# A change to a kernel

A Trainium2 kernel in raw Bass. Each change is traced through the code before it is run; then its result is given, and at the end why.

## The kernel

This version passes the check below. Parts that the changes do not touch are left out, as marked.

~~~python
from contextlib import ExitStack
import math
import numpy as np
import concourse.bass as bass
from concourse import mybir
class Batch:
    def __init__(self, n, pair, par, base=0):
        self.n, self.pair, self.par, self.base = n, pair, par, base
        self.row = n - base
    def plus(self, d):
        return Batch(self.n + d, self.pair + (self.par + d) // 2, (self.par + d) % 2, self.base)
class Steps:
    def __init__(self, *names):
        self.names = names
    def after(self, batch, name):
        return batch.n * len(self.names) + (self.names.index(name) + 1)
    def after_row(self, batch, name):
        return batch.row * len(self.names) + (self.names.index(name) + 1)
def whole(n, base=0):
    return Batch(base + n, (base + n) // 2, n % 2, base)
def flamingo_block(nc, x, ctxT, maskT, g_xattn, g_ffn, wqT, bq, wkT, bk, wvT, bv, woT, bo,
# ... lines 22 to 25 left out
    NB, S, H = x.shape
    T = ctxT.shape[2]
    F = w1T.shape[1]
    P = 128
    KT = H // P
    HD = 16
    QR = 32
    NQ = P // QR
    NG = NB * S // P
    RING = 2 * P
    NPR = KT * NQ
    PW = 2 * S
    NT = -(-T // P)
    TT = -(-T // NT)
    TL = [min(TT, T - n * TT) for n in range(NT)]
    NCH = 3
    TPC = NT // NCH
    CW = TPC * TT
    CL = [sum(TL[TPC * u:TPC * (u + 1)]) for u in range(NCH)]
    STEPS = 2
# ... lines 46 to 48 left out
    NSC = 2
    NE = 6
    VISIT = 4
    NKS = 2
    LAG = 2
    ITEM = 4
    FH = F // 2
    FT = -(-F // P)
    FL = F - (FT - 1) * P
    EPS = 1e-5
    QMAX = 127.0
    MAGIC = 12582912.0
    CLIP = 50.0
# ... lines 62 to 67 stand in the diff
    with es:
        def sb(name, shape, dt=f32):
            return es.enter_context(nc.sbuf_tensor(name, shape, dt))
        def bank(name):
            return es.enter_context(nc.psum_tensor(name, [P, 512], f32))
        def sem(name):
            return es.enter_context(nc.semaphore(name))
        identf, identb = sb("identf", [P, P]), sb("identb", [P, P], bf16)
        ones = sb("ones", [P, P])
# ... lines 77 to 79 left out
        wv_hi, wv_lo = sb("wv_hi", [P, KT, H], f32r), sb("wv_lo", [P, KT, H], f32r)
        bq_c, bk_c, bv_c = sb("bq_c", [P, KT]), sb("bk_c", [P, KT]), sb("bv_c", [P, KT])
        scal_row = sb("scal_row", [1, 4])
        tanh_row = sb("tanh_row", [1, 4])
        scal = sb("scal", [P, 4])
        gamma_t, beta_t, bo_t = sb("gamma_t", [P, H]), sb("beta_t", [P, H]), sb("bo_t", [P, H])
        w12q = sb("w12q", [P, KT, 2 * F], bf16)
# ... lines 87 to 91 left out
        watch = sb("watch", [P, NB, 8])
# ... lines 93 to 98 left out
        xn = sb("xn", [S, H])
        stat, mv = sb("stat", [S, 6]), sb("mv", [S, 2])
        x_ve, x_rstd = sb("x_ve", [S, 1]), sb("x_rstd", [S, 1])
        minus_half = sb("minus_half", [P, 1])
        xnT = sb("xnT", [P, KT, S])
# ... lines 104 to 116 stand in the diff
        zt, pT, oT = sb("zt", [P, KT, S]), sb("pT", [P, KT, S]), sb("oT", [P, KT, RING])
        zs = zt
        dl = sb("dl", [P, H])
        dstat, dmv = sb("dstat", [P, 6]), sb("dmv", [P, 2])
        d_ve, d_rstd, d_r = sb("d_ve", [P, 1]), sb("d_rstd", [P, 1]), sb("d_r", [P, 1])
        dn_p, x1 = sb("dn", [P, H]), sb("x1", [P, H])
        dn = dn_p[:, :]
        x2n, x2r = dl, dn
        x2q = sb("x2q", [P, H], bf16)
# ... lines 126 to 132 left out
        wv = e_sb[5][:, 0:KT * H].rearrange("p (k n) -> p k n", k=KT)
        bv_rep = dn_p[:, 0:KT * P].rearrange("p (k n) -> p k n", k=KT)
        gb_row, bo_row = e_sb[5][0:1, KT * H:KT * H + 2 * H], y_out[0:1, :]
        bv_row = dl[0:1, :]
        w1s = [th[:, :], gs[:, :]]
        w2s = [us[:, :], w3q[:, :, :].rearrange("p k n -> p (k n)").bitcast(f32)[:, 0:F]]
        w3s = care[:, 0:FT * H]
        m_in = hi_all[:, :, :].bitcast(i32)
        sc = [es.enter_context(nc.psum_tensor(f"sc{i}", [P, 2, 512], f32)) for i in range(NSC)]
        cb = [bank(f"cb{i}") for i in range(2)]
        mb = bank("mb")
        pvb = bank("pvb")
        mb16 = mb[:, :].bitcast(bf16)
        s_wk, s_wq, s_wv = sem("s_wk"), sem("s_wq"), sem("s_wv")
        s_bias, s_gates, s_rows = sem("s_bias"), sem("s_gates"), sem("s_rows")
        s_w, s_mask = sem("s_w"), sem("s_mask")
        s_setp, s_setv = sem("s_setp"), sem("s_setv")
        s_seta, s_sett = sem("s_seta"), sem("s_sett")
        waited, waited_pool, waited_sp = sem("waited"), sem("waited_pool"), sem("waited_sp")
# ... lines 152 to 157 stand in the diff
        pool_res, dve_att = sem("pool_res"), sem("dve_att")
        odd_known, care_known = sem("odd_known"), sem("care_known")
        care_c, care_k, care_v = sem("care_c"), sem("care_k"), sem("care_v")
        care_x, care_q, care_d, care_y = sem("care_x"), sem("care_q"), sem("care_d"), sem("care_y")
        sc_ready, exp_done = sem("sc_ready"), sem("exp_done")
        clip_done, pv_done = sem("clip_done"), sem("pv_done")
        pe_ctx, pe_x, pe_post = sem("pe_ctx"), sem("pe_x"), sem("pe_post")
        split_done, k_lo_done = sem("split_done"), sem("k_lo_done")
        k_hi_done, v_done, act_post = sem("k_hi_done"), sem("v_done"), sem("act_post")
        dve_x, dve_post = sem("dve_x"), sem("dve_post")
        act_x, result_done = sem("act_x"), sem("result_done")
        pool_x, pool_post = sem("pool_x"), sem("pool_post")
        CLEAN = ("gt", "lt", "pos", "nan", "put_gt", "put_lt")
        SPLIT = Steps(*(f"{p}{u}" for u in range(NCH) for p in ("hi", "lo")))
        CTX = Steps(*(f"{w}{u}{i}" for u in range(NCH) for w in ("k", "v") for i in range(2)))
        KE = Steps(*(f"{u}{o}" for u in range(NCH) for o in range(KT)))
# ... lines 174 to 188 stand in the diff
        GUARD_C = Steps(*(f"{u}{k}{i}{c}" for u in range(NCH) for k in range(KT) for i in range(len(pieces))
                          for c in CLEAN))
        GUARD_K = Steps(*(f"{u}{o}{i}{c}" for u in range(NCH) for o in range(KT) for i in range(len(pieces))
                          for c in ("sum", *CLEAN, "hi", "lo")))
        GUARD_V = Steps(*(f"{n}{a}{c}" for n in range(NT) for a in range(2) for c in ("sum", *CLEAN, "less")))
        GUARD_X = Steps("norm", *CLEAN)
        GUARD_Q = Steps(*(f"{k}{c}" for k in range(KT) for c in CLEAN))
# ... lines 196 to 202 stand in the diff
            before = 3 * b.pair + (3 * b.par + u) // 2
# ... lines 204 to 209 stand in the diff
                return None
            return whole(g, NG if b.base else 0)
        def res_count(g):
            return 16 * (g.row // 2 + 1 + ((NG + 1 - g.row % 2) // 2 if g.base else 0))
        def ring(row, count):
            start = row % RING
            first = min(count, RING - start)
            return [(0, slice(start, start + first))] + ([(first, slice(0, count - first))] if first < count else [])
        x_rows, out_rows = x.rearrange("b s h -> (b s) h"), out.rearrange("b s h -> (b s) h")
        def st_slot(b, u):
            return (NCH * b.par + u) % NKS
        SETV = {}
# ... lines 222 to 238 left out
        def _(sp):
            def load_x(b):
                sp.dma_start(x_in[b.par][:, :], x[bass.ds(b.row, 1), :, :].rearrange("o s h -> (o s) h")
                             ).then_inc(x_loaded[b.par], 16)
            def load_c(b, u):
                slot, _n = c_slot(b, u)
# ... lines 245 to 251 stand in the diff
                    ob, ou = (b, u - NKS) if u >= NKS else (b.plus(-1), u - NKS + NCH)
# ... lines 253 to 261 stand in the diff
                sp.wait_ge(result_done, g.n + 1)
                sp.dma_start(out_rows[P * g.row:P * (g.row + 1), :], y_out[:, :]).then_inc(stored, 16)
            def load_res(g):
                if g.row >= 2:
                    sp.wait_ge(dve_post, D_V.after(g.plus(-2), "x1"))
                elif g.base:
                    sp.wait_ge(dve_post, D_V.after(whole(NG - 1), "x1"))
                sp.dma_start(x_res[g.par][:, :], x_rows[P * g.row:P * (g.row + 1), :]).then_inc(res_loaded[g.par], 16)
            load_x(whole(0))
            sp.dma_start(wk, wkT.rearrange("(k p) n -> p k n", p=P)).then_inc(s_wk, 16)
            load_c(whole(0), 0)
            load_c(whole(0), 1)
# ... lines 274 to 293 stand in the diff
                if full_group(b):
                    load_res(full_group(b))
                if nxt:
                    sp.wait_ge(split_done, SPLIT.after(b.plus(1), "lo0"))
# ... lines 298 to 304 stand in the diff
                if nxt:
                    stack_k(b.plus(1), 0)
                if nxt2:
                    sp.wait_ge(split_done, SPLIT.after(b.plus(1), "lo2"))
                    load_c(b.plus(2), 1)
            def passes(base):
                if base:
                    load_x(whole(0, base))
                    load_c(whole(0, base), 0)
                    load_c(whole(0, base), 1)
# ... lines 315 to 321 stand in the diff
                load_c(whole(1, base), 1)
# ... lines 323 to 329 stand in the diff
                sp.wait_ge(stored, 16 * (last.n + 1))
            passes(0)
            again(sp, passes)
        @block.gpsimd
        def _(pool):
            nc.gpsimd.memset(hi_all[:, NT - 1, :], 0.0)
            nc.gpsimd.memset(w3s[:, (FT - 1) * H:FT * H], 0.0).then_inc(s_setp, 1)
# ... lines 337 to 339 left out
            nc.gpsimd.memset(minus_half[:, :], -0.5).then_inc(s_setp, 1)
            pool.wait_ge(s_setp, SETP["fill"])
# ... lines 342 to 349 stand in the diff
                pool.wait_ge(s_setv, SETV["hi_all"])
                if b.n >= 2:
                    pool.wait_ge(clip_done, TILE.after(b.plus(-2), NT - 1))
                nc.gpsimd.tensor_copy(hi_b[b.par][:, :],
# ... lines 354 to 363 stand in the diff
                if not g.base and g.row == 0:
                    pool.wait_ge(s_setv, SETV["beta"])
                alone()
# ... lines 367 to 385 stand in the diff
                nc.gpsimd.tensor_tensor(tiny[:, 4:5], tiny[:, 3:4], k_tanh[:, :], ALU.mult).then_inc(pool_post, 1)
                pool.wait_ge(pool_post, D_P.after(b, "ct"))
                alone()
                nc.gpsimd.tensor_scalar(tiny[:, 5:6], tiny[:, 4:5], tiny[:, 3:4], wmean[:, 1:2], ALU.mult, ALU.mult
                                        ).then_inc(pool_post, 1)
            def stack_q(b):
                pool.wait_ge(dve_x, X_V.after(b, "lo"))
                alone()
# ... lines 394 to 402 stand in the diff
                    if n == 3:
                        if nxt:
# ... lines 405 to 410 stand in the diff
                        ffn_factors(gd)
                    if n == 8 and nxt:
                        stack_q(b.plus(1))
                    if n == 11 and full_group(b):
                        residual(full_group(b))
                    if n == 11 and nxt2:
                        x_rstd_of(b.plus(2))
            def passes(base):
                if base:
# ... lines 420 to 427 stand in the diff
                for n in range(NB - 2):
                    batch(whole(n, base), True)
# ... lines 430 to 435 left out
            passes(0)
            again(pool, passes)
# ... lines 438 to 462 stand in the diff
                act.wait_ge(sc_ready, SCORE.after(b, q))
                if k == 0 and not (isinstance(b.n, int) and b.n == 0 and n < NE):
                    act.wait_ge(pv_done, TILE.after(b, n) - NE)
                nc.scalar.activation(e_sb[e_slot(b, n)][0:TL[n], k * SW:(k + 1) * SW].rearrange("p (o c) -> p o c", o=2),
                                     sc[q % NSC][0:TL[n], :, 0:2 * PW],
                                     ACT.Exp, scale=HD ** -0.5).then_inc(exp_done, 1)
            def k_head(b, u, o):
                slot, n = c_slot(b, u)
                act.wait_ge(pe_ctx, CTX.after(b, f"k{u}{o}"))
# ... lines 472 to 478 stand in the diff
                n = TPC * u + 2 * i
                act.wait_ge(pe_ctx, CTX.after(b, f"v{u}{i}"))
# ... lines 481 to 528 left out
            def batch(b, own, nxt):
                c, gd, ge = b.plus(1), full_group(b.plus(-1)), full_group(b.plus(-2))
                for n in range(NT):
                    if n < ITEM + 1 and own:
                        ctx_item(b, n - (ITEM + 1) + NT)
                    if n >= ITEM + 1 and nxt:
                        ctx_item(c, n - (ITEM + 1))
                    exps(b, n, 0)
                    if ge and n == 1:
                        h_turned(ge)
                    if nxt and n == 4:
                        x_turned(c)
                    if nxt and n == 5:
                        x_query(c)
                    if gd and n == 7:
                        x2_turned(gd)
                    if gd and n in (9, 10):
# ... lines 546 to 564 stand in the diff
                batch(e, True, False)
                last = full_group(e)
# ... lines 567 to 575 left out
        def _(dve):
            done = []
            def sv(name, ins):
                done.append(name)
                ins.then_inc(s_setv, 1)
# ... lines 581 to 583 left out
            def alone():
                dve.sem_inc(waited, 1)
# ... lines 586 to 635 left out
            def k_rest(b, u, o):
                slot, n = c_slot(b, u)
                w = CL[u]
                dve.wait_ge(k_hi_done, KE.after(b, f"{u}{o}"))
                if b.base:
                    for i, p in enumerate(pieces):
                        cols = slice(p.start, min(p.stop, w))
                        t = g_k[:, 0:cols.stop - cols.start]
                        hi, lo = k_hi[slot][:, o, cols], k_lo[slot][:, o, cols]
                        V.tensor_scalar(t, cb[o][:, cols], bk_c[:, o:o + 1], None, ALU.add).then_inc(care_k, 1)
                        dve.wait_ge(care_k, GUARD_K.after_row(b, f"{u}{o}{i}sum"))
                        guard(t, care_k, GUARD_K, b, f"{u}{o}{i}")
                        V.tensor_copy(hi, t).then_inc(care_k, 1)
                        dve.wait_ge(care_k, GUARD_K.after_row(b, f"{u}{o}{i}hi"))
                        V.tensor_tensor(lo, t, hi.bitcast(f32), ALU.subtract).then_inc(care_k, 1)
                        dve.wait_ge(care_k, GUARD_K.after_row(b, f"{u}{o}{i}lo"))
                    dve.sem_inc(k_lo_done, 1)
                    return
                V.scalar_tensor_tensor(k_lo[slot][:, o, 0:w], cb[o][:, 0:w], bk_c[:, o:o + 1],
                                       k_hi[slot][:, o, 0:w].bitcast(f32), ALU.add, ALU.subtract,
                                       accum_out=watched(b, KT * u + o)).then_inc(k_lo_done, 1)
# ... lines 657 to 662 left out
            def xv(ins):
                ins.then_inc(dve_x, 1)
            def x_wait(b, name):
                dve.wait_ge(dve_x, X_V.after(b, name))
            def x_stats(b):
                xi = x_in[b.par]
                dve.wait_ge(x_loaded[b.par], 16 * (b.pair + 1))
                xv(V.bn_stats(stat[:, :], xi[:, :]))
            def x_aggr(b):
# ... lines 672 to 677 stand in the diff
                if b.base:
                    norm.then_inc(care_x, 1)
                    dve.wait_ge(care_x, GUARD_X.after_row(b, "norm"))
                    guard(xn[:, :], care_x, GUARD_X, b, "")
                    dve.sem_inc(dve_x, 1)
                else:
                    xv(norm)
            def q_head(b):
                dve.wait_ge(act_x, X_A.after(b, "bd11"))
                if not (isinstance(b.n, int) and b.n < 1):
                    pb = b.plus(-1)
                    dve.wait_ge(q_stacked[pb.par], 16 * 3 * NQ * (pb.pair + 1))
                if b.base:
                    for k in range(KT):
                        guard(bd[:, k, :, :].rearrange("p a s -> p (a s)"), care_q, GUARD_Q, b, f"{k}")
                xv(V.tensor_copy(bd_hi[:, :, :, :], bd[:, :, :, :]))
            def q_rest(b):
                x_wait(b, "hi")
                lo, q, hi = (t[:, :, :, :].rearrange("p k a s -> p (k a s)") for t in (bd_lo, bd, bd_hi))
                if b.base:
                    xv(V.tensor_tensor(lo, q, hi.bitcast(f32), ALU.subtract))
                else:
                    xv(V.scalar_tensor_tensor(lo, q, 0.0, hi.bitcast(f32), ALU.add, ALU.subtract,
                                              accum_out=watched(b, KT * NCH)))
            def dv(ins):
                ins.then_inc(dve_post, 1)
            def d_wait(b, name):
                dve.wait_ge(dve_post, D_V.after(b, name))
# ... lines 706 to 741 left out
            def delta_stats(b):
                d_wait(b, "dl")
                dv(V.bn_stats(dstat[:, :], dl[:, :]))
            def delta_aggr(b):
# ... lines 746 to 753 stand in the diff
                dve.wait_ge(pool_res, b.n + 1)
                d_wait(b, "dg")
                dv(V.scalar_tensor_tensor(x1[:, :], dn, d_r[:, :], x_res[b.par][:, :], ALU.mult, ALU.add))
            def x1_stats(b):
                d_wait(b, "x1")
                dv(V.bn_stats(dstat[:, :], x1[:, :]))
            def x1_aggr(b):
# ... lines 761 to 766 stand in the diff
            def x2_max(b):
                d_wait(b, "x2n")
                dv(V.tensor_reduce(tiny[:, 0:1], x2n[:, :], AX.X, ALU.max, apply_absolute_value=True))
            def x2_scale(b):
                d_wait(b, "amax")
# ... lines 772 to 804 left out
            def result(b):
# ... lines 806 to 810 left out
                if b.base:
# ... lines 812 to 814 left out
                    V.tensor_scalar(y_out[:, :], y_out[:, :], tiny[:, 11:12], None, ALU.add).then_inc(result_done, 1)
                else:
                    y.then_inc(result_done, 1)
            def batch(b, nxt, prev, nxt2=True, own=True):
# ... lines 819 to 824 stand in the diff
                        k_rest(b, NCH - 1, n - (ITEM - 3))
                    if nxt and n > ITEM and (n - ITEM - 1) % 4 < 2:
# ... lines 827 to 846 left out
                    if b.base:
                        w = n - (ITEM + 1) + (0 if n > ITEM else NT)
                        if w % 4 >= 2 and (nxt if n > ITEM else own):
                            v_guard(c if n > ITEM else b, w // 4, w % 4 - 2)
# ... lines 851 to 865 stand in the diff
                    if prev:
# ... lines 867 to 909 left out
            dve.wait_ge(s_gates, 16 * 3)
            sv("rs", V.tensor_scalar(tanh_row[:, 2:3], scal_row[:, 2:3], 0.0, 0.3, ALU.max, ALU.min))
# ... lines 912 to 927 stand in the diff
            split_head(b0, 2)
            k_rest(b0, 1, 0)
# ... lines 930 to 936 left out
            def means():
                dve.wait_ge(s_sett, 2)
                sv("mean", V.tensor_reduce(wmean[:, :], mb[:, 0:6].rearrange("p (w k) -> p w k", k=2), AX.X, ALU.add))
                sw("mean")
                sv("mclip", V.tensor_scalar(wmean[:, :], wmean[:, :], 1.0 / (H * F), 1e-5, ALU.mult, ALU.max))
                sw("mclip")
                sv("recip", V.reciprocal(wscale[:, :], wmean[:, :]))
                sv("kt", V.tensor_scalar(k_tanh[:, :], wmean[:, 0:1], 0.5, None, ALU.mult))
                sv("ky", V.tensor_scalar(k_y[:, :], wmean[:, 2:3], scal[:, 1:2], None, ALU.mult))
                sw("recip")
            def w12_scaled(i, k):
# ... lines 948 to 1027 left out
        def _(pe):
            T_ = nc.tensor
            def setup_rows():
# ... lines 1031 to 1037 left out
                for k in range(KT):
                    last = T_.matmul(sc[0][:, 1, 0:H], bv_rep[:, k, :], wo[:, k, :], start=False, stop=k == KT - 1)
# ... lines 1040 to 1051 stand in the diff
                    pe.wait_ge(exp_done, SCORE.after(b, q) - NSC)
                t0 = (n % TPC) * TT
# ... lines 1054 to 1061 stand in the diff
                    pe.wait_ge(clip_done, TILE.after(b, n))
                    if n % 2 == 0:
                        pe.wait_ge(v_done, VE.after(b, f"{n // TPC}{(n % TPC) // 2}"))
                        if b.base:
                            pe.wait_ge(care_v, GUARD_V.after_row(b, f"{n + 1}1less"))
                    if n == 0 and not first_batch:
                        pe.wait_ge(dve_att, A_V.after(b.plus(-1), "z1"))
                e = e_sb[e_slot(b, n)]
                for a in range(2):
                    for j in range(NQ):
                        pr = half * NQ + j
                        col = half * PW + a * S
                        last = T_.matmul(pvb[QR * j:QR * (j + 1), col:col + S],
                                         v_sb[0:TL[n], n, pr, 2 * a:2 * a + 2, :].rearrange("p x d -> p (x d)"),
                                         e[0:TL[n], pr * PW + a * S:pr * PW + (a + 1) * S],
                                         start=(n == 0 and half == 0 and a == 0), stop=(n == NT - 1),
                                         skip_group_check=True)
                if half == 1:
                    last.then_inc(pv_done, 1)
            def k_item(b, u, o, half):
                slot, n = c_slot(b, u)
# ... lines 1083 to 1097 left out
            def v_item(b, u, i, half):
# ... lines 1099 to 1102 left out
                t0 = (2 * i + half) * TT
# ... lines 1104 to 1116 left out
            def x_turn(b, user, older):
                pe.wait_ge(dve_x, X_V.after(b, "xn"))
                if user:
# ... lines 1120 to 1126 stand in the diff
                last.then_inc(pe_x, 1)
            def x_query(b):
                pe.wait_ge(act_x, X_A.after(b, "xnT"))
# ... lines 1130 to 1175 left out
            def batch(b, own, nxt, prev):
                c, d = b.plus(1), b.plus(-1)
                gd, ge = full_group(d), full_group(b.plus(-2))
                first = not prev
                for n in range(NT):
# ... lines 1181 to 1187 left out
                    def attend():
                        if has_pv:
                            for pb, pn in group:
                                pv(pb, pn, 0, first)
# ... lines 1192 to 1198 stand in the diff
                    if nxt:
# ... lines 1200 to 1203 left out
                    if gd:
                        if n == 3:
                            delta(gd, d)
                        if n == 7:
                            if nxt:
                                pe.wait_ge(act_x, X_A.after(c, "bd11"))
                            x2_turn(gd)
                        if n == 8:
                            up(gd, 0, 0)
# ... lines 1213 to 1227 stand in the diff
            for w in range(NT - ITEM):
                if w == 2:
                    setup_rows()
                    pe.wait_ge(s_setv, SETV["wv_lo"])
# ... lines 1232 to 1234 left out
            def passes(base):
# ... lines 1236 to 1242 left out
                for n in range(NB - 1):
                    batch(whole(n, base), True, True, n > 0)
# ... lines 1245 to 1263 stand in the diff
            again(pe, passes)
_INS = ['x', 'ctxT', 'maskT', 'g_xattn', 'g_ffn', 'wqT', 'bq', 'wkT', 'bk', 'wvT', 'bv', 'woT', 'bo',
# ... lines 1266 to 1291 left out
~~~

## The check

Each version is built for the chip and then run in the instruction-level simulator with its race detector on. The run must end, and the outputs must be finite and agree with the reference within bounds. A version can fail by a data race, a semaphore race, a deadlock, NaN or inf, wrong values, a read of memory that it has not written, or a refusal by the build. The simulator fills memory that was never written with NaN and refuses most reads of bytes that still belong to an earlier tile.

## Change 1, to the kernel above

~~~diff
--- before.py
+++ after.py
@@ -62,6 +62,7 @@
     E_LO, E_HI = float(np.exp(-CLIP)), float(np.exp(CLIP))
     FMAX = float(np.finfo(np.float32).max)
     INF_TO = 10000.0
+    PREPARED = [(0, 5), (0, 9), (1, 1)]
     assert NB * S % P == 0 and 2 * NT % NE == 0 and (STEPS * NT) % NSC == 0 and NB % 2 == 0 and NB >= 8
     assert all(c % 2 == 0 for c in CL) and STEPS * SW == EW
     es = ExitStack()
@@ -104,13 +105,13 @@
         bqm = sb("bqm", [P, KT, 2])
         bd = sb("bd", [P, KT, 2, S])
         bd_hi, bd_lo = sb("bd_hi", [P, KT, 2, S], f32r), sb("bd_lo", [P, KT, 2, S], f32r)
-        q_st = [sb(f"q_st{i}", [3 * QR, KT, NQ, PW], f32r) for i in range(2)]
+        q_st = [sb(f"q_st{i}", [3 * QR, NQ, KT, PW], f32r) for i in range(2)]
         c_in = [sb(f"c_in{i}", [P, KT, CW]) for i in range(2)]
         c_hi = [sb(f"c_hi{i}", [P, KT, CW], f32r) for i in range(2)]
         c_lo = [sb(f"c_lo{i}", [P, KT, CW], f32r) for i in range(2)]
         k_hi = [sb(f"k_hi{i}", [P, KT, CW], f32r) for i in range(2)]
         k_lo = [sb(f"k_lo{i}", [P, KT, CW], f32r) for i in range(2)]
-        k_st = [sb(f"k_st{i}", [3 * QR, KT, NQ, CW], f32r) for i in range(NKS)]
+        k_st = [sb(f"k_st{i}", [3 * QR, NQ, KT, CW], f32r) for i in range(NKS)]
         v_sb = sb("v_sb", [TT, NT, NPR, 4, HD])
         hi_b = [sb(f"hi_b{i}", [TT, NT]) for i in range(2)]
         e_sb = [sb(f"e_sb{i}", [P, EW]) for i in range(NE)]
@@ -152,6 +153,7 @@
         x_loaded = [sem(f"x_loaded{i}") for i in range(2)]
         c_loaded = [sem(f"c_loaded{i}") for i in range(2)]
         q_stacked = [sem(f"q_stacked{i}") for i in range(2)]
+        k_stacked_last = sem("k_stacked_last")
         k_stacked = [sem(f"k_stacked{u}") for u in range(NCH)]
         stored = sem("stored")
         res_loaded = [sem(f"res_loaded{i}") for i in range(2)]
@@ -174,15 +176,15 @@
         VE = Steps(*(f"{u}{i}" for u in range(NCH) for i in range(2)))
         TILE = Steps(*range(NT))
         SCORE = Steps(*range(NT * STEPS))
-        X_V = Steps("stats", "aggr", "xn", "hi", "lo")
+        X_V = Steps("stats", "aggr", "var", "xn", "hi", "lo")
         X_A = Steps("xnT", *(f"bd{k}{a}" for k in range(KT) for a in range(2)))
-        X_P = Steps("var", "rstd", "mask")
+        X_P = Steps("rstd", "mask")
         X_T = Steps("xT", "q")
         A_V = Steps("p0", "z0", "p1", "z1", "zs", "rz", "oT")
-        D_V = Steps("dl", "stats", "aggr", "dg", "x1", "stats2", "aggr2",
-                    "x2n", "amax", "ainv", "as", "round", "x2q",
+        D_V = Steps("dl", "stats", "aggr", "var", "dg", "x1", "stats2", "aggr2",
+                    "var2", "x2n", "amax", "ainv", "as", "round", "x2q",
                     "ha0", "hb0", "ha1", "hb1", "hmax", "hinv", "hs", "hround", "hq", "cy")
-        D_P = Steps("var", "rstd", "r", "var2", "rstd2", "ct", "cu")
+        D_P = Steps("r", "rstd2", "ct", "cu")
         D_T = Steps("delta", "x2T", "g0", "u0", "g1", "u1", "hT", "y")
         D_A = Steps("x2T", "t0", "g0", "u0", "t1", "g1", "u1", "hT")
         pieces = [slice(a, min(a + H, CW)) for a in range(0, CW, H)]
@@ -196,7 +198,7 @@
         GUARD_D = Steps("sum", *CLEAN)
         GUARD_Y = Steps("y", "nan")
         SETP = {name: i + 1 for i, name in enumerate(("zero", "fill", "identf", "identb", "rest"))}
-        SETA = {name: i + 1 for i, name in enumerate(("wv_hi", "tanh", "bvb0", "bvb1", "abs0", "abs1", "abs2", "abs3",
+        SETA = {name: i + 1 for i, name in enumerate(("tanh", "bvb0", "bvb1", "wv_hi", "abs0", "abs1", "abs2", "abs3",
                                                       "abs4", "abs5"))}
         def c_slot(b, u):
             g = b.plus(u)
@@ -204,6 +206,9 @@
             return g.par, before
         def e_slot(b, n):
             return (NT * b.par + n) % NE
+        def stacked_count(b, u):
+            own = b.base or isinstance(b.n, int) and b.n == NB - 1
+            return 16 * 3 * NQ * (b.n + 1) - (16 * 3 * (NQ - NQ // 2) if own and u == NCH - 1 else 0)
         def full_group(b):
             g = S * (b.row + 1) // P - 1
             if b.row < 0 or g < S * b.row // P:
@@ -245,7 +250,7 @@
                 src = ctxT[bass.ds(b.row, 1), :, u * CW:u * CW + CL[u]]
                 sp.dma_start(c_in[slot][:, :, 0:CL[u]], src.rearrange("o (k p) t -> p (o k) t", p=P)
                              ).then_inc(c_loaded[slot], 16)
-            def stack_k(b, u):
+            def stack_k(b, u, quads=range(NQ)):
                 slot, _n = c_slot(b, u)
                 sp.wait_ge(k_lo_done, KE.after(b, f"{u}{KT - 1}"))
                 if not (isinstance(b.n, int) and b.n == 0 and u < NKS):
@@ -253,9 +258,9 @@
                     if b.base:
                         sp.sem_inc(waited_sp, 1)
                     sp.wait_ge(sc_ready, SCORE.after(ob, STEPS * TPC * (ou + 1) - 1))
-                for j in range(NQ):
+                for j in quads:
                     for part, src in enumerate((k_hi, k_hi, k_lo)):
-                        sp.dma_start(k_st[st_slot(b, u)][QR * part:QR * (part + 1), :, j, 0:CL[u]].bitcast(f32),
+                        sp.dma_start(k_st[st_slot(b, u)][QR * part:QR * (part + 1), j, :, 0:CL[u]].bitcast(f32),
                                      src[slot][QR * j:QR * (j + 1), :, 0:CL[u]].bitcast(f32)
                                      ).then_inc(k_stacked[u], 16)
             def store(g):
@@ -274,20 +279,25 @@
             for dst, src in ((gb_row[:, 0:H], gamma), (gb_row[:, H:2 * H], beta), (bo_row, bo), (bv_row, bv)):
                 sp.dma_start(dst, src.rearrange("(o n) -> o n", o=1)).then_inc(s_rows, 16)
             sp.dma_start(wo[:, :, :], woT.rearrange("(k p) n -> p k n", p=P)).then_inc(s_rows, 16)
-            for k in range(KT):
-                sp.dma_start(w1s[k], w1T[k * P:(k + 1) * P, :]).then_inc(s_w, 16)
-            for k in range(KT):
-                sp.dma_start(w2s[k], w2T[k * P:(k + 1) * P, :]).then_inc(s_w, 16)
-            sp.wait_ge(s_setp, SETP["zero"])
-            w3v = w3s.rearrange("p (k n) -> p k n", k=FT)
-            sp.dma_start(w3v[:, 0:FT - 1, :], w3T[0:(FT - 1) * P, :].rearrange("(k p) n -> p k n", p=P)).then_inc(s_w, 16)
-            sp.dma_start(w3v[0:FL, FT - 1, :], w3T[(FT - 1) * P:F, :]).then_inc(s_w, 16)
-            sp.dma_start(m_in[:, 0:NT - 1, :], maskT[0:(NT - 1) * TT, :].rearrange("(n p) b -> p n b", p=TT)
-                         ).then_inc(s_mask, 16)
-            sp.dma_start(m_in[0:TL[-1], NT - 1, :], maskT[(NT - 1) * TT:T, :]).then_inc(s_mask, 16)
-            def batch(b, own, nxt, nxt2):
+            def load_mask():
+                sp.wait_ge(s_setp, SETP["zero"])
+                sp.dma_start(m_in[:, 0:NT - 1, :], maskT[0:(NT - 1) * TT, :].rearrange("(n p) b -> p n b", p=TT)
+                             ).then_inc(s_mask, 16)
+                sp.dma_start(m_in[0:TL[-1], NT - 1, :], maskT[(NT - 1) * TT:T, :]).then_inc(s_mask, 16)
+            def load_first_weights():
+                for k in range(KT):
+                    sp.dma_start(w1s[k], w1T[k * P:(k + 1) * P, :]).then_inc(s_w, 16)
+                for k in range(KT):
+                    sp.dma_start(w2s[k], w2T[k * P:(k + 1) * P, :]).then_inc(s_w, 16)
+            def load_third_weights():
+                w3v = w3s.rearrange("p (k n) -> p k n", k=FT)
+                sp.dma_start(w3v[:, 0:FT - 1, :], w3T[0:(FT - 1) * P, :].rearrange("(k p) n -> p k n", p=P)).then_inc(s_w, 16)
+                sp.dma_start(w3v[0:FL, FT - 1, :], w3T[(FT - 1) * P:F, :]).then_inc(s_w, 16)
+            def batch(b, own, nxt, nxt2, last_quads=range(NQ)):
                 if own:
                     stack_k(b, 1)
+                if not b.base and b.row == 0:
+                    load_first_weights()
                 if nxt2:
                     sp.wait_ge(dve_x, X_V.after(b, "xn"))
                     load_x(b.plus(2))
@@ -298,7 +308,9 @@
                     load_c(b.plus(1), 2)
                 if full_group(b.plus(-2)):
                     store(full_group(b.plus(-2)))
-                stack_k(b, 2)
+                stack_k(b, 2, last_quads)
+                if not b.base and b.row == 0:
+                    load_third_weights()
                 if nxt2:
                     sp.wait_ge(split_done, SPLIT.after(b.plus(1), "lo1"))
                     load_c(b.plus(2), 0)
@@ -315,7 +327,9 @@
                 load_x(whole(1, base))
                 sp.wait_ge(split_done, SPLIT.after(whole(0, base), "lo0"))
                 load_c(whole(0, base), 2)
-                stack_k(whole(0, base), 0)
+                if not base:
+                    load_mask()
+                stack_k(whole(0, base), 0, range(NQ) if base else range(NQ // 2))
                 sp.wait_ge(split_done, SPLIT.after(whole(0, base), "lo1"))
                 load_c(whole(1, base), 0)
                 sp.wait_ge(split_done, SPLIT.after(whole(0, base), "lo2"))
@@ -323,7 +337,7 @@
                 for n in range(NB - 2):
                     batch(whole(n, base), True, True, True)
                 batch(whole(NB - 2, base), True, True, False)
-                batch(whole(NB - 1, base), True, False, False)
+                batch(whole(NB - 1, base), True, False, False, range(NQ) if base else range(NQ // 2))
                 last = full_group(whole(NB - 1, base))
                 store(last.plus(-1))
                 store(last)
@@ -342,8 +356,9 @@
             for m in (identf, identb):
                 nc.gpsimd.affine_select(out=m[:, :], in_=m[:, :], compare_op=ALU.not_equal, fill=1.0, base=0,
                                         pattern=[[-1, P]], channel_multiplier=1).then_inc(s_setp, 1)
+            nc.gpsimd.memset(v_sb[:, :, :, 1:3, :], 1.0 + 1e-8)
             nc.gpsimd.memset(hq[:, F:FT * P], 0.0)
-            nc.gpsimd.memset(watch[:, :, :], 0.0)
+            nc.gpsimd.memset(watch[:, :, :], 0.0).then_inc(s_setp, 1)
             def alone():
                 pool.sem_inc(waited_pool, 1)
             def mask_of(b):
@@ -354,10 +369,7 @@
                                       hi_all[:, :, bass.ds(b.row, 1)].rearrange("p n o -> p (n o)")
                                       ).then_inc(pool_x, 1)
             def x_rstd_of(b):
-                pool.wait_ge(dve_x, X_V.after(b, "aggr"))
-                alone()
-                nc.gpsimd.tensor_scalar(x_ve[:, :], mv[:, 1:2], EPS, None, ALU.add).then_inc(pool_x, 1)
-                pool.wait_ge(pool_x, X_P.after(b, "var"))
+                pool.wait_ge(dve_x, X_V.after(b, "var"))
                 nc.gpsimd.tensor_tensor(x_rstd[:, :], x_ve[:, :], minus_half[0:S, :], ALU.pow).then_inc(pool_x, 1)
             def residual(g):
                 pool.wait_ge(res_loaded[g.par], res_count(g))
@@ -367,19 +379,10 @@
                 nc.gpsimd.tensor_tensor(x_res[g.par][:, :], x_res[g.par][:, :], beta_t[:, :], ALU.add
                                         ).then_inc(pool_res, 1)
             def delta_rstd(b):
-                pool.wait_ge(dve_post, D_V.after(b, "aggr"))
-                alone()
-                nc.gpsimd.tensor_scalar(d_ve[:, :], dmv[:, 1:2], scal[:, 3:4], EPS, ALU.mult, ALU.add
-                                        ).then_inc(pool_post, 1)
-                pool.wait_ge(pool_post, D_P.after(b, "var"))
-                nc.gpsimd.tensor_tensor(d_rstd[:, :], d_ve[:, :], minus_half[:, :], ALU.pow).then_inc(pool_post, 1)
-                pool.wait_ge(pool_post, D_P.after(b, "rstd"))
-                nc.gpsimd.tensor_tensor(d_r[:, :], d_rstd[:, :], scal[:, 2:3], ALU.mult).then_inc(pool_post, 1)
+                pool.wait_ge(dve_post, D_V.after(b, "var"))
+                nc.gpsimd.tensor_tensor(d_r[:, :], d_ve[:, :], minus_half[:, :], ALU.pow).then_inc(pool_post, 1)
             def x1_rstd(b):
-                pool.wait_ge(dve_post, D_V.after(b, "aggr2"))
-                alone()
-                nc.gpsimd.tensor_scalar(d_ve[:, :], dmv[:, 1:2], EPS, None, ALU.add).then_inc(pool_post, 1)
-                pool.wait_ge(pool_post, D_P.after(b, "var2"))
+                pool.wait_ge(dve_post, D_V.after(b, "var2"))
                 nc.gpsimd.tensor_tensor(d_rstd[:, :], d_ve[:, :], minus_half[:, :], ALU.pow).then_inc(pool_post, 1)
             def ffn_factors(b):
                 pool.wait_ge(dve_post, D_V.after(b, "ainv"))
@@ -394,9 +397,20 @@
                 for j in range(NQ):
                     for part, src in enumerate((bd_hi, bd_lo, bd_hi)):
                         nc.gpsimd.dma_start(
-                            q_st[b.par][QR * part:QR * (part + 1), :, j, :].bitcast(f32),
+                            q_st[b.par][QR * part:QR * (part + 1), j, :, :].bitcast(f32),
                             src[QR * j:QR * (j + 1), :, :, :].rearrange("p k a s -> p k (a s)").bitcast(f32)
                         ).then_inc(q_stacked[b.par], 16)
+            def stack_last(b):
+                slot, _n = c_slot(b, NCH - 1)
+                pool.wait_ge(k_lo_done, KE.after(b, f"{NCH - 1}{KT - 1}"))
+                alone()
+                pool.wait_ge(sc_ready, SCORE.after(b, STEPS * TPC * (NCH - NKS) - 1))
+                for j in range(NQ // 2, NQ):
+                    for part, src in enumerate((k_hi, k_hi, k_lo)):
+                        nc.gpsimd.dma_start(
+                            k_st[st_slot(b, NCH - 1)][QR * part:QR * (part + 1), j, :, 0:CL[-1]].bitcast(f32),
+                            src[slot][QR * j:QR * (j + 1), :, 0:CL[-1]].bitcast(f32)
+                        ).then_inc(k_stacked_last, 16)
             def batch(b, nxt, nxt2=True):
                 gd = full_group(b.plus(-1))
                 for n in range(NT):
@@ -405,6 +419,8 @@
                             mask_of(b.plus(1))
                         if gd:
                             delta_rstd(gd)
+                        if not nxt and not b.base:
+                            stack_last(b)
                     if n == 4 and gd:
                         x1_rstd(gd)
                     if n == 5 and gd:
@@ -420,8 +436,6 @@
                     nc.gpsimd.memset(big_pos, INF_TO)
                     nc.gpsimd.memset(big_neg, -INF_TO).then_inc(care_known, 1)
                 x_rstd_of(whole(0, base))
-                if not base:
-                    nc.gpsimd.memset(v_sb[:, :, :, 1:3, :], 1.0 + 1e-8).then_inc(s_setp, 1)
                 stack_q(whole(0, base))
                 mask_of(whole(0, base))
                 x_rstd_of(whole(1, base))
@@ -438,25 +452,36 @@
         @block.scalar
         def _(act):
             act.dma_start(wq[:, :, :], wqT.rearrange("(k p) n -> p k n", p=P)).then_inc(s_wq, 16)
+            for i, src in enumerate((g_xattn, g_ffn, res_scale)):
+                act.dma_start(scal_row[:, i:i + 1], src.rearrange("(o n) -> o n", o=1)).then_inc(s_gates, 16)
             for dst, src in ((bq_c, bq), (bk_c, bk), (bv_c, bv)):
                 act.dma_start(dst[:, :], src.rearrange("(k p) -> p k", p=P), allow_slow_non_contiguous=True
                               ).then_inc(s_bias, 16)
             act.dma_start(wv, wvT.rearrange("(k p) n -> p k n", p=P)).then_inc(s_wv, 16)
-            for i, src in enumerate((g_xattn, g_ffn, res_scale)):
-                act.dma_start(scal_row[:, i:i + 1], src.rearrange("(o n) -> o n", o=1)).then_inc(s_gates, 16)
-            act.wait_ge(s_wv, 16)
-            nc.scalar.activation(wv_hi[:, :, :], wv, ACT.Copy).then_inc(s_seta, 1)
             act.wait_ge(s_gates, 16 * 3)
             nc.scalar.activation(tanh_row[:, 0:2], scal_row[:, 0:2], ACT.Tanh).then_inc(s_seta, 1)
-            act.wait_ge(s_setp, SETP["fill"])
-            act.wait_ge(s_bias, 16 * 3)
-            for k in range(KT):
-                nc.scalar.activation(bv_rep[:, k, :], ones[:, :], ACT.Copy, scale=bv_c[:, k:k + 1]).then_inc(s_seta, 1)
+            def value_bias():
+                act.wait_ge(s_setp, SETP["fill"])
+                act.wait_ge(s_bias, 16 * 3)
+                for k in range(KT):
+                    nc.scalar.activation(bv_rep[:, k, :], ones[:, :], ACT.Copy, scale=bv_c[:, k:k + 1]
+                                         ).then_inc(s_seta, 1)
+            def value_weights():
+                act.wait_ge(s_wv, 16)
+                nc.scalar.activation(wv_hi[:, :, :], wv, ACT.Copy).then_inc(s_seta, 1)
+            def stack_first(b):
+                act.wait_ge(k_lo_done, KE.after(b, f"0{KT - 1}"))
+                for j in range(NQ // 2, NQ):
+                    for part, src in enumerate((k_hi, k_hi, k_lo)):
+                        act.dma_start(k_st[0][QR * part:QR * (part + 1), j, :, 0:CL[0]].bitcast(f32),
+                                      src[0][QR * j:QR * (j + 1), :, 0:CL[0]].bitcast(f32)).then_inc(k_stacked[0], 16)
             weights = [*w1s, *w2s, w3s[:, 0:FT * H // 2], w3s[:, FT * H // 2:FT * H]]
             unused = [*(w12q[:, i // 2, (i % 2) * F:(i % 2 + 1) * F] for i in range(4)),
-                      *(e_sb[i][:, 0:FT * H // 2] for i in range(2))]
+                      *(w12q[:, i, 0:FT * H // 2] for i in range(KT))]
             def magnitudes(i):
-                act.wait_ge(s_w, 16 * 6)
+                act.wait_ge(s_w, 16 * 6 if i >= 4 else 16 * 4)
+                if i >= 4:
+                    act.wait_ge(s_seta, SETA[f"abs{2 * i - 7}"])
                 nc.scalar.activation(unused[i], weights[i], ACT.Abs, accum_out=wabs[:, i:i + 1]).then_inc(s_seta, 1)
             def exps(b, n, k):
                 q = n * STEPS + k
@@ -472,7 +497,7 @@
                 if not (isinstance(b.n, int) and 3 * b.n + u < 2):
                     pu = (u - 2) % NCH
                     pb = b if u == 2 else b.plus(-1)
-                    act.wait_ge(k_stacked[pu], 16 * 3 * NQ * (pb.n + 1))
+                    act.wait_ge(k_stacked[pu], stacked_count(pb, pu))
                 nc.scalar.activation(k_hi[slot][:, o, 0:CL[u]], cb[o][:, 0:CL[u]], ACT.Identity,
                                      bias=bk_c[:, o:o + 1]).then_inc(k_hi_done, 1)
             def v_out(b, u, i):
@@ -546,19 +571,24 @@
                         ffn_up(gd, n - 9)
                     if gd and n in (8, 9):
                         ffn_gate(gd, n - 8)
+                    if not b.base and (b.row, n) in PREPARED:
+                        for i in range(2):
+                            magnitudes(2 * PREPARED.index((b.row, n)) + i)
                     exps(b, n, 1)
             def passes(base):
-                act.wait_ge(s_setv, SETV["bqm11"])
                 x_turned(whole(0, base))
+                if not base:
+                    value_bias()
+                    act.wait_ge(s_setv, SETV["bqm11"])
                 x_query(whole(0, base))
+                if not base:
+                    value_weights()
                 for w in range(NT - (ITEM + 1)):
                     ctx_item(whole(0, base), w)
-                    if w >= 3 and not base:
-                        for i in range(2 * w - 6, min(2 * w - 4, 6)):
-                            magnitudes(i)
+                    if w == 1 and not base:
+                        stack_first(whole(0))
                 act.wait_ge(s_setv, SETV["bv"])
                 act.wait_ge(s_setp, SETP["rest"])
-                act.wait_ge(s_seta, SETA["abs5"])
                 for n in range(NB - 1):
                     batch(whole(n, base), True, True)
                 e = whole(NB - 1, base)
@@ -672,6 +702,8 @@
                 x_wait(b, "stats")
                 alone()
                 xv(V.bn_aggr(mv[:, :], stat[:, :]))
+                x_wait(b, "aggr")
+                xv(V.tensor_scalar(x_ve[:, :], mv[:, 1:2], EPS, None, ALU.add))
             def x_norm(b):
                 dve.wait_ge(pool_x, X_P.after(b, "rstd"))
                 norm = V.tensor_scalar(xn[:, :], x_in[b.par][:, :], mv[:, 0:1], x_rstd[:, :], ALU.subtract, ALU.mult)
@@ -746,8 +778,10 @@
                 d_wait(b, "stats")
                 alone()
                 dv(V.bn_aggr(dmv[:, :], dstat[:, :]))
+                d_wait(b, "aggr")
+                alone()
+                dv(V.tensor_scalar(d_ve[:, :], dmv[:, 1:2], scal[:, 3:4], EPS, ALU.mult, ALU.add))
             def delta_gamma(b):
-                d_wait(b, "aggr")
                 dv(V.scalar_tensor_tensor(dn, dl[:, :], dmv[:, 0:1], gamma_t[:, :], ALU.subtract, ALU.mult))
             def first_sum(b):
                 dve.wait_ge(pool_post, D_P.after(b, "r"))
@@ -761,6 +795,8 @@
                 d_wait(b, "stats2")
                 alone()
                 dv(V.bn_aggr(dmv[:, :], dstat[:, :]))
+                d_wait(b, "aggr2")
+                dv(V.tensor_scalar(d_ve[:, :], dmv[:, 1:2], EPS, None, ALU.add))
             def x1_norm(b):
                 dve.wait_ge(pool_post, D_P.after(b, "rstd2"))
                 dv(V.tensor_scalar(x2n[:, :], x1[:, :], dmv[:, 0:1], d_rstd[:, :], ALU.subtract, ALU.mult))
@@ -819,6 +855,8 @@
                 c, d = b.plus(1), b.plus(-1)
                 gd, ge = full_group(d), full_group(b.plus(-2))
                 for n in range(NT):
+                    if not b.base and b.row == 1 and n == 3:
+                        means()
                     if nxt and n % 4 == 1:
                         split_head(c, n // 4)
                     if own and n in (ITEM - 3, ITEM - 2):
@@ -851,15 +889,12 @@
                     if ge and n == 0:
                         for step in (h_scale, h_round, h_quant):
                             step(ge)
-                    if not b.base and b.row == 0:
-                        if n == 1:
-                            means()
-                        if n in (2, 3, 4, 6, 7, 8):
+                    if not b.base and b.row == 1:
+                        if n in (3, 4, 5, 6, 7, 8):
                             for k in range(KT):
-                                (w12_scaled, w12_low, w12_high)[n % 6 - 2 if n < 6 else n - 6](n // 6, k)
-                    if not b.base and b.row == 1:
-                        if n in (7, 8, 9):
-                            (w3_scaled, w3_low, w3_high)[n - 7]()
+                                (w12_scaled, w12_low, w12_high)[(n - 3) % 3]((n - 3) // 3, k)
+                        if n in (9, 10, 11):
+                            (w3_scaled, w3_low, w3_high)[n - 9]()
                     if nxt2 and n == 9:
                         x_stats(b.plus(2))
                         x_aggr(b.plus(2))
@@ -912,16 +947,16 @@
             split_rest(b0, 1)
             sw("rs")
             sv("rs2", V.tensor_tensor(tanh_row[:, 3:4], tanh_row[:, 2:3], tanh_row[:, 2:3], ALU.mult))
+            q_head(b0)
+            q_rest(b0)
+            k_rest(b0, 0, 0)
+            k_rest(b0, 0, 1)
             dve.wait_ge(s_seta, SETA["wv_hi"])
             sv("wv_lo", V.tensor_tensor(wv_lo[:, :, :], wv, wv_hi[:, :, :].bitcast(f32), ALU.subtract))
-            q_head(b0)
-            k_rest(b0, 0, 0)
-            q_rest(b0)
-            k_rest(b0, 0, 1)
             dve.wait_ge(s_sett, 1)
             sv("scal", V.tensor_copy(scal[:, :], sc[1][:, 1, 0:4]))
             sw("scal")
-            sv("gamma", V.tensor_scalar(gamma_t[:, :], sc[0][:, 0, 0:H], scal[:, 0:1], None, ALU.mult))
+            sv("gamma", V.tensor_scalar(gamma_t[:, :], sc[0][:, 0, 0:H], scal[:, 0:1], scal[:, 2:3], ALU.mult, ALU.mult))
             sv("beta", V.tensor_scalar(beta_t[:, :], sc[0][:, 0, H:2 * H], scal[:, 0:1], None, ALU.mult))
             sv("bo", V.tensor_copy(bo_t[:, :], sc[0][:, 1, 0:H]))
             sv("bv", V.tensor_copy(bv_t[:, :], sc[0][:, 1, H:2 * H]))
@@ -1040,12 +1075,14 @@
                 last.then_inc(s_sett, 1)
             def weight_sums():
                 pe.wait_ge(s_seta, SETA["abs5"])
-                pe.wait_ge(act_x, X_A.after(whole(0), "bd11"))
+                pe.wait_ge(act_x, X_A.after(whole(1), "bd11"))
                 T_.matmul(mb[:, 0:6], ones[:, :], wabs[:, :], start=True, stop=True).then_inc(s_sett, 1)
             def scores(b, n, k):
                 q = n * STEPS + k
                 if k == 0 and n % TPC == 0:
-                    pe.wait_ge(k_stacked[n // TPC], 16 * 3 * NQ * (b.n + 1))
+                    pe.wait_ge(k_stacked[n // TPC], stacked_count(b, n // TPC))
+                    if not b.base and b.row == NB - 1 and n // TPC == NCH - 1:
+                        pe.wait_ge(k_stacked_last, 16 * 3 * (NQ - NQ // 2))
                     if n == 0:
                         pe.wait_ge(q_stacked[b.par], 16 * 3 * NQ * (b.pair + 1))
                 if not (isinstance(b.n, int) and b.n == 0 and q < NSC):
@@ -1054,8 +1091,8 @@
                 for e in range(SPB):
                     pr = SPB * k + e
                     last = T_.matmul(sc[q % NSC][0:TL[n], e // 2, (e % 2) * PW:(e % 2 + 1) * PW],
-                                     k_st[st_slot(b, n // TPC)][:, pr // NQ, pr % NQ, t0:t0 + TL[n]],
-                                     q_st[b.par][:, pr // NQ, pr % NQ, :], start=True, stop=True)
+                                     k_st[st_slot(b, n // TPC)][:, pr % NQ, pr // NQ, t0:t0 + TL[n]],
+                                     q_st[b.par][:, pr % NQ, pr // NQ, :], start=True, stop=True)
                 last.then_inc(sc_ready, 1)
             def pv(b, n, half, first_batch=False):
                 if half == 0:
@@ -1120,7 +1157,7 @@
                     pe.wait_ge(dve_post, D_V.after(user, "dl"))
                 elif older:
                     pe.wait_ge(result_done, older.n + 1)
-                elif not b.base and b.row == 1:
+                elif not b.base and b.row == 2:
                     pe.wait_ge(s_setv, SETV["mean"])
                 for k in range(KT):
                     last = T_.transpose(mb[:, k * S:(k + 1) * S], xn[:, k * P:(k + 1) * P], identf[0:S, 0:S])
@@ -1192,7 +1229,7 @@
                                 pv(pb, pn, 1, first)
                     scores(b, n, 0)
                     context(0)
-                    if first and n == 0 and not b.base:
+                    if not b.base and b.row == 1 and n == 2:
                         weight_sums()
                     if ge and n == 2:
                         down(ge)
@@ -1213,15 +1250,25 @@
                         if n in (9, 10):
                             up(gd, n - 9, 1)
                     attend()
+                    if not nxt and n == NT - 1:
+                        for pn in range(NT - VISIT, NT - LAG):
+                            pv(b, pn, 0)
+                            pv(b, pn, 1)
                     if ge and n == 1:
                         h_turn(ge)
                     if gd and n == 9:
                         up(gd, 1, 0)
                     scores(b, n, 1)
                     context(1)
+            def keep_warm(bank, count):
+                for _ in range(count):
+                    T_.matmul(bank[:, 0:P], ones[:, :], ones[:, :], start=True, stop=True)
             b0 = whole(0)
+            pe.wait_ge(s_setp, SETP["fill"])
+            keep_warm(cb[1], 24)
             pe.wait_ge(s_setp, SETP["identb"])
             x_turn(b0, None, None)
+            keep_warm(cb[1], 5)
             pe.wait_ge(s_wq, 16)
             x_query(b0)
             pe.wait_ge(s_setv, SETV["wk_lo"])
@@ -1245,19 +1292,23 @@
                 e = whole(NB - 1, base)
                 batch(e, True, False, True)
                 last = full_group(e)
-                for n in range(NT - VISIT, NT):
+                for n in range(NT - LAG, NT):
                     pv(e, n, 0)
                     pv(e, n, 1)
                 h_turn(last.plus(-1))
                 down(last.plus(-1))
+                keep_warm(cb[0], 8)
                 delta(last, e)
+                keep_warm(cb[0], 10)
                 if not base:
                     pe.wait_ge(odd_known, 2)
                     T_.matmul(pvb[:, 0:1], ones[:, :], odd[:, :], start=True, stop=True).then_inc(s_sett, 1)
+                keep_warm(cb[0], 12)
                 x2_turn(last)
                 for i in range(2):
                     up(last, i, 0, sc[0][:, i, :])
                     up(last, i, 1, sc[1][:, i, :])
+                keep_warm(cb[0], 18)
                 h_turn(last)
                 down(last)
             passes(0)
~~~

### Trace

1. Hunks in order.
- `PREPARED = [(0, 5), (0, 9), (1, 1)]`: when the ACT weight magnitudes run.
- `q_st`, `k_st`: the `KT` and `NQ` dims are swapped. New semaphore `k_stacked_last`.
- `X_V`/`D_V` gain "var"/"var2"; `X_P`/`D_P` lose them; `SETA` is reordered. `stacked_count` is new.
- SP: `stack_k` takes `quads`; mask, first four weights and third weight are loaded separately, the weights inside batch 0.
- Pool: the `v_sb` memset moves earlier, `watch` carries "rest", the variance steps go, `stack_last` is new.
- ACT: DMA order, `value_bias`, `value_weights`, `stack_first`, `magnitudes` on `w12q` scratch with two `s_w` counts.
- DVE: variance ops, `means` and weight quantising in row 1, setup order, `gamma` times `scal[:, 2:3]`.
- PE: `weight_sums` in row 1, `stacked_count` waits, early `pv`, `keep_warm` on `cb`.

2. Swapped layout. Writers use `[..., j, :, 0:CL[u]]`; the reader uses `pr % NQ, pr // NQ`. The old reader had `pr // NQ, pr % NQ` against `:, j`. All sites agree, and the size is unchanged.

3. `k_stacked[0]` for batch 0. SP issues `range(NQ // 2)`, 2*3 DMAs = 96. ACT's `stack_first` issues `range(2, 4)`, 96. The wait is `16*3*NQ*1` = 192, the full sum, so no subset can meet it. The next increment is `stack_k(b1, 0)`, which waits on `sc_ready` for scores of chunk 1 of batch 0. Those scores follow PE's 192 wait for chunk 0. ACT's `k_head` for u=2 also waits for 192, after both halves are issued. Closed.

4. Last batch. SP gives `k_stacked[2]` 96 for n = NB-1, so the total is 192*NB-96, and `stacked_count` subtracts 96. Pool's half goes to `k_stacked_last`, waited for as 16*3*2 = 96. In the base pass SP issues all quads, so each count is 192*(n+1)-96, and `b.base` covers that. Could `stack_last` block Pool for ever? It waits for score 7 (n=3, k=1) of that batch. It sits behind `delta_rstd(gd)`, which PE feeds with `delta` at n=3, just before that score. No cycle shows.

5. Variance steps. DVE writes `x_ve`, then Pool waits for `X_V` "var". `d_ve` is written for "var"; Pool turns it into `d_r`; `first_sum` waits for "r" before "var2" rewrites `d_ve`; `x1_norm` waits for "rstd2". The residual scale formerly in `d_r` is now in `gamma_t`, read after `sw("scal")`. `delta_gamma` lost its "aggr" wait, but `delta_aggr` now waits for "aggr" before "var". Closed.

6. SETA order. ACT runs tanh 1, bvb0 2, bvb1 3, wv_hi 4, abs0..5 at 5..10; the new tuple says the same. SETP: zero, fill, identf, identb, then `watch` as "rest" = 5. The `v_sb` memset precedes it on Pool. DVE's first use of `watch` follows `x_norm`, whose "rstd" comes after these memsets on Pool.

7. Magnitude scratch. `unused[4]` is `w12q[:, 0, 0:FT*H//2]`, overlapping abs0 and abs1 outputs; i=4 waits for `abs1`, i=5 for `abs3`. DVE overwrites `w12q` only after `means`, which waits for `s_sett` 2, and `weight_sums` waits for abs5. Closed.

8. The `s_w` counts. ACT: `act.wait_ge(s_w, 16 * 6 if i >= 4 else 16 * 4)`. At (0, 5), `magnitudes(0)` waits for 64 and reads `w1s[0]`. The first four DMAs are issued by `load_first_weights`, the other two by `load_third_weights`; all six increment the same `s_w`. Can the last two be in flight before the 64 wait has been passed? SP between the two calls waits for: `X_V` "xn" of b0, `split_done` lo0 of b1, `k_lo_done` for chunk 2, and `sc_ready` with `SCORE.after(b0, STEPS*TPC*1 - 1)`. The v-items are two pairs per chunk, so TPC is 4 and that score is q=7, n=3.

9. Does any of those follow ACT's wait at n=5? Score 7 needs `exp_done` of 6, thus exps through n=2. `k_lo_done` for chunk 2 comes from DVE at n=1 and n=2; `split_done` lo0 of b1 starts with `split_head` at n=1. None needs ACT to reach n=5. No SP line waits on `s_w` either. So SP may issue the two `w3s` DMAs while some of the first four are unfinished.

10. Does the queue rescue it? All six are from SP. The Trainium skill (DMA: Bandwidth & Descriptors) says completion is not FIFO per issuing engine. With two in flight sharing one semaphore, a later DMA's partial increments can fill an earlier wait's count. Example: three first-weight DMAs at 48, the fourth at 8, and a `w3s` DMA at 8 gives 64 with `w2s[1]` partly unlanded. The last row tile, `w3v[0:FL, FT - 1, :]`, may use few engines, and by the same page its semaphore then gets 16 − k at once. The wait can thus be met by different increments. The old code waited for all `16 * 6`, so it had no such gap.

11. Is the usage unlike the rest of the kernel? `c_loaded`, `x_loaded`, `res_loaded` are split by slot, and `k_stacked` by chunk. `s_bias`, `s_gates` are waited for at full count. The 64 of 96 stands alone among the printed DMA waits with more increments unordered behind it. The wait of 96 at (1, 1) is complete and sound.

12. Remaining places. `weight_sums` writes `mb` at row 1, n=2, after "bd11" of batch 1; the `x_turn` of row 2 waits for SETV "mean". DVE's `means` at n=3 waits for PE at n=2, which needs ACT only at (1, 1): no cycle. `keep_warm` reads `ones` after "fill". Its tail use of `cb[0]` follows `pv`, which waited for `v_done` and, in the base pass, `care_v`, so the bank's readers are finished. The early `pv` of tiles 8 and 9 at n=11 needs clips of exps already issued. SETV's table is left out; the printed relative order of `sv` calls is unchanged.

13. Ranking. The layout, counts, scratch and moved setup close. What remains is step 10: the 64 wait on `s_w` with two further increments unordered behind it. It stands in the structure on every schedule, whichever DMA lands first in practice, so a detector of semaphore races should refuse the first `magnitudes` wait in batch 0. Stale weights would be a second effect, less likely to occur. The forecast is a semaphore race; the doubt is whether the detector credits one queue's DMAs with order.

Verdict before the run: it fails with a semaphore race (chance of passing: 25 in 100).

### Result

The version failed with a semaphore race.

~~~text
SemaphoreRace: SP (I-113) increments semaphore 106:s_w from 64 to 80 and is not ordered after Activation (I-5491)'s wait for it >= 64, which can be met by SP (I-91) (incremented it to 16), SP (I-92) (incremented it to 32), SP (I-93) (incremented it to 48), SP (I-94) (incremented it to 64) and also by SP (I-92) (incremented it to 32), SP (I-93) (incremented it to 48), SP (I-94) (incremented it to 64) and this update: on hardware the wait may pass after either.
~~~

## Trying a fix

Steps 8 to 10 found this fault: SP I-91 to I-94 are the first four weight loads, I-113 is a `w3s` load taking `s_w` from 64 to 80, and I-5491 is the wait for 64. A repair must order both `w3s` increments after the counted four; an SP wait does this and keeps the total of 96.

~~~diff
--- before.py
+++ after.py
@@ -291,4 +291,5 @@
                     sp.dma_start(w2s[k], w2T[k * P:(k + 1) * P, :]).then_inc(s_w, 16)
             def load_third_weights():
+                sp.wait_ge(s_w, 16 * 4)
                 w3v = w3s.rearrange("p (k n) -> p k n", k=FT)
                 sp.dma_start(w3v[:, 0:FT - 1, :], w3T[0:(FT - 1) * P, :].rearrange("(k p) n -> p k n", p=P)).then_inc(s_w, 16)
~~~

SP now issues the `w3s` loads only after all four counted increments have landed, so neither can help meet the wait for 64. The four loads are already issued and depend on no later SP work, so no cycle arises. The total stays 96, which also suits any wait in the left-out lines. The remaining risk is a second fault in the moved setup, the early `pv` or the warming matmuls, hidden by this message. Chance of passing: 77 in 100.

The patched version passed the check.

The pass confirms that `sp.wait_ge(s_w, 16 * 4)` cures the race and keeps every hunk; the patched version was not run on a chip. SP gives up overlapping the `w3s` loads with the first four, and its later DMAs queue behind the wait. "A repair must order both `w3s` increments after the counted four" is too strong: ordering them after ACT's wait, or counting them on another semaphore, would do too. No hunk was tested alone.

## Why change 1 failed

A wait for a count is sound when each further increment is ordered after the wait, or after the increments that it counted. That is the detector's rule, and the Trainium skill (DMA: Bandwidth & Descriptors) gives the same arithmetic for DMAs in flight on one semaphore. Before the change, each `magnitudes` call waited for 96, which needed all six loads.

On a chip the wait could pass with part of `w1s` or `w2s` not landed, and `wabs` would sum stale bytes. Not run.

The trace in hindsight. The forecast of a semaphore race was right, and steps 8 to 10 decided it. The example in step 10, 48 + 8 + 8 = 64, recounts correctly; the message swaps whole increments of 16. The count of four row tiles per chunk in step 8 was inferred, since the value of NT is not printed. Step 12 left the SETV table unseen. The result settles step 13's doubt: the detector does not take the completion increments of DMAs issued from SP as ordered by their issue. The patched version keeps every hunk and passes, which agrees with what steps 2 to 7 closed but proves no hunk singly.

To carry over. When a group of DMA loads on one semaphore is split so that a consumer waits for only part of the total, check that every later increment of that semaphore is ordered after that wait or after the increments it counts; issue order on one queue gives neither.
